# A change to a kernel

A Trainium2 kernel in Tile for eight cores. Each change is traced through the code before it is run; then its result is given, and at the end why.

## The kernel

This version passes the check below. Lines that stand in the diff are not repeated here, as marked.

~~~python
# ... lines 1 to 14 stand in the diff
    inv = 1.0 / 10000.0 ** (np.arange(0, 64, 2, dtype=np.float32) / 64)
    fr = np.outer(np.arange(1024, dtype=np.float32), inv)
    cos = np.concatenate([np.cos(fr), np.cos(fr)], -1)[:, ::2].T
# ... lines 18 to 24 stand in the diff
            for two in range(2):
                row = h * 64 + 2 * i + two
# ... lines 27 to 33 stand in the diff
    out = outs[0]
    rope_np, cst_np = _tables()
    rope_d = nc.inline_tensor(rope_np, name="rope_tab")
    cst_d = nc.inline_tensor(cst_np, name="cst_tab")
    x_d = ins[pre + "x"]
    import contextlib
# ... lines 40 to 325 stand in the diff
~~~

## The check

Each version is built for the chip and then run in the instruction-level simulator with its race detector on. The run must end, and the outputs must be finite and agree with the reference within bounds. A version can fail by a data race, a semaphore race, a deadlock, NaN or inf, wrong values, a read of memory that it has not written, or a refusal by the build. The simulator fills memory that was never written with NaN and refuses most reads of bytes that still belong to an earlier tile. Tile gives a tile its slot at its first write; tiles of one tag take their slots in the order in which the code first writes them, while other ready work may be reordered; a deadlock over slots is found when the kernel is built.

## Change 1, to the kernel above

~~~diff
--- before.py
+++ after.py
@@ -1,14 +1,15 @@
 import numpy as np
 from concourse import bass, mybir
 dt = mybir.dt
-F16, BF, F32, I32 = dt.float16, dt.bfloat16, dt.float32, dt.int32
+F16, BF, F32 = dt.float16, dt.bfloat16, dt.float32
 ACT = mybir.ActivationFunctionType
 ALU = mybir.AluOpType
-AX = mybir.AxisListType
 PSUM = bass.MemoryType.PSUM
 EPS = 1e-5
-NP_ = 8
-CHUNKS = [(0, 256), (256, 128), (384, 128)]
+NJ = 4
+OWN_POS = [0, 1, 5, 7]
+PAR_POS = [2, 3, 4, 6]
+SEGS = [(256, 256), (0, 128), (128, 128), (512, 256), (768, 128), (896, 128)]
 def input_shard_spec():
     return {"L0_attn_x": (("core_a", "core_b"), None, None)}
 def _tables():
@@ -18,7 +19,14 @@
     sin = np.concatenate([np.sin(fr), np.sin(fr)], -1)[:, ::2].T
     C = np.concatenate([cos, cos, cos, cos], 0)
     S = np.concatenate([-sin, sin, -sin, sin], 0)
-    rope = np.stack([C, S], 1).reshape(128, 2, 2, 512).transpose(2, 0, 1, 3)
+    tab = np.stack([C, S], 1)
+    rope = np.zeros((2, 128, 2, 1024), np.float32)
+    for half in range(2):
+        for t in range(4):
+            own = half * 512 + 4 * np.arange(128) + t
+            par = (1 - half) * 512 + 4 * np.arange(128) + t
+            rope[half, :, :, OWN_POS[t] * 128 : OWN_POS[t] * 128 + 128] = tab[:, :, own]
+            rope[half, :, :, PAR_POS[t] * 128 : PAR_POS[t] * 128 + 128] = tab[:, :, par]
     perm = np.zeros((128, 256), np.float32)
     for h in range(2):
         for i in range(32):
@@ -27,7 +35,7 @@
                 perm[row, h * 64 + two * 32 + i] = 1
                 perm[row, 128 + h * 64 + (1 - two) * 32 + i] = 1
     cst = np.concatenate([np.eye(128, dtype=np.float32), perm], 1)
-    return np.ascontiguousarray(rope).astype(np.float16), cst.astype(np.float16)
+    return rope.astype(np.float16), cst.astype(np.float16)
 def kernel(tc, ins, outs):
     nc = tc.nc
     pre = "L0_attn_"
@@ -40,286 +48,425 @@
     st = contextlib.ExitStack()
     with st:
         cp = st.enter_context(tc.tile_pool(name="const", bufs=1))
-        wp = st.enter_context(tc.tile_pool(name="work", bufs=3))
+        wp = st.enter_context(tc.tile_pool(name="work", bufs=4))
         pS = st.enter_context(tc.tile_pool(name="pS", bufs=2, space=PSUM))
         pO = st.enter_context(tc.tile_pool(name="pO", bufs=1, space=PSUM))
-        pM = st.enter_context(tc.tile_pool(name="pM", bufs=3, space=PSUM))
+        pM = st.enter_context(tc.tile_pool(name="pM", bufs=2, space=PSUM))
+        pY = st.enter_context(tc.tile_pool(name="pY", bufs=1, space=PSUM))
+        snd01 = cp.tile([128, 2, 128], F16, name="snd01")
+        snd2 = cp.tile([128, 1, 128], F16, name="snd2")
+        snd3 = cp.tile([128, 1, 128], F16, name="snd3")
+        rcv01 = cp.tile([128, 8, 256], F16, name="rcv01")
+        rcv2 = cp.tile([128, 8, 128], F16, name="rcv2")
+        rcv3 = cp.tile([128, 8, 128], F16, name="rcv3")
+        mine = cp.tile([128, 4, 128], BF, name="mine")
+        every = [cp.tile([128, 8, 128], BF, name=f"every{t}") for t in range(4)]
+        cc = st.enter_context(
+            tc.collective(
+                replica_groups=[list(range(8))],
+                shared_outs=[rcv01[:], rcv2[:], rcv3[:]] + [e[:] for e in every],
+                sems=7,
+            )
+        )
+        st.enter_context(tc.manual_schedule())
         def mm(o, l, r, start=True, stop=True, **kw):
             return nc.tensor.matmul(o, l, r, start=start, stop=stop, **kw)
-        def bank(dtype=F32, name="m"):
-            return pM.tile([128, 512 if dtype == F32 else 1024], dtype, name=name, tag="m")
+        def bank(tag="m", dtype=F32):
+            if tag == "m":
+                return pM.tile([128, 512 if dtype == F32 else 1024], dtype, name="bm", tag="m")
+            if tag == "pt":
+                return pY.tile([128, 512], F16, name="bpt", tag="pt")
+            return pY.tile([128, 128], F32, name=tag, tag=tag)
+        held = set()
+        def lock(name):
+            while name in held:
+                yield
+            held.add(name)
         pid = nc.sync.partition_id()
         half = nc.sync.snap(pid & 1)
+        ppid = nc.gpsimd.partition_id()
+        ph = nc.gpsimd.snap(1 - (ppid & 1))
+        pr = nc.s_assert_within(ppid >> 1, 0, 3)
         x_sb = cp.tile([128, 8, 128], BF, name="x_sb")
         cst = cp.tile([128, 384], F16, name="cst")
-        rope = cp.tile([128, 2, 2, 512], F16, name="rope")
-        x3 = x_d[0, :, :].rearrange("(g t p) d -> g p t d", g=2, p=128)
-        nc.sync.dma_start(out=x_sb[:, 0:4, :], in_=x3[bass.ds(half, 1)].squeeze(0) if False else x_d[0, bass.ds(half * 512, 512), :].rearrange("(t p) d -> p t d", p=128))
+        rope = cp.tile([128, 2, 1024], F16, name="rope")
+        xo = x_d[0, bass.ds(half * 512, 512), :].rearrange("(p t) d -> p t d", t=4)
+        xp = x_d[0, bass.ds((1 - half) * 512, 512), :].rearrange("(p t) d -> p t d", t=4)
+        nc.sync.dma_start(out=x_sb[:, 0:2, :], in_=xo[:, 0:2, :])
+        nc.sync.dma_start(out=x_sb[:, 2:4, :], in_=xp[:, 0:2, :])
         wdn = cp.tile([128, 128], BF, name="wdn")
+        nc.scalar.dma_start(out=cst[:], in_=cst_d[:, :])
         nc.scalar.dma_start(out=wdn[0:64, :], in_=ins[pre + "w_down_q"][:, :])
         nc.scalar.dma_start(out=wdn[64:128, :], in_=ins[pre + "w_down_kv"][:, :])
-        nc.scalar.dma_start(out=cst[:], in_=cst_d[:, :])
         sb2 = cp.tile([128, 2], BF, name="sb2")
-        nc.scalar.dma_start(out=sb2[:, 0:1], in_=ins[pre + "ln_scale"][:].unsqueeze(1))
-        nc.scalar.dma_start(out=sb2[:, 1:2], in_=ins[pre + "ln_bias"][:].unsqueeze(1))
-        nc.sync.dma_start(out=x_sb[:, 4:8, :], in_=x_d[0, bass.ds((1 - half) * 512, 512), :].rearrange("(t p) d -> p t d", p=128))
-        wqk = cp.tile([128, 8, 128], BF, name="wqk")
-        nc.scalar.dma_start(out=wqk[:, :, 0:64], in_=ins[pre + "w_up_q"][:, :].rearrange("(t p) c -> p t c", p=128))
-        nc.scalar.dma_start(out=wqk[:, :, 64:128], in_=ins[pre + "w_up_k"][:, :].rearrange("(t p) c -> p t c", p=128))
-        nc.sync.dma_start(out=rope[:, 0, :, :], in_=rope_d[bass.ds(half, 1), :, :, :].rearrange("o p a b -> p (o a) b"))
-        nc.sync.dma_start(out=rope[:, 1, :, :], in_=rope_d[bass.ds(1 - half, 1), :, :, :].rearrange("o p a b -> p (o a) b"))
-        wo = cp.tile([128, 1024], BF, name="wo")
-        nc.gpsimd.dma_start(out=wo[:], in_=ins[pre + "w_out"][:, :])
-        wv = cp.tile([128, 8, 128], BF, name="wv")
+        nc.gpsimd.dma_start(out=sb2[:, 0:1], in_=ins[pre + "ln_scale"][:].unsqueeze(1))
+        nc.gpsimd.dma_start(out=sb2[:, 1:2], in_=ins[pre + "ln_bias"][:].unsqueeze(1))
+        wqk = cp.tile([128, 4, 128], BF, name="wqk")
+        nc.sync.dma_start(out=wqk[:, :, 0:64], in_=ins[pre + "w_up_q"][bass.ds(half * 512, 512), :].rearrange("(t p) c -> p t c", p=128))
+        nc.sync.dma_start(out=wqk[:, :, 64:128], in_=ins[pre + "w_up_k"][bass.ds(half * 512, 512), :].rearrange("(t p) c -> p t c", p=128))
+        nc.sync.dma_start(out=x_sb[:, 4::2, :], in_=xp[:, 2:4, :])
+        nc.sync.dma_start(out=x_sb[:, 5::2, :], in_=xo[:, 2:4, :])
+        for a in range(2):
+            nc.sync.dma_start(
+                out=rope[:, :, 512 * a : 512 * a + 512],
+                in_=rope_d[bass.ds(half, 1), :, :, 512 * a : 512 * a + 512].rearrange("o p a b -> p (o a) b"),
+            )
+        cka = cp.tile([128, 8, 65], F16, name="cka")
+        nc.gpsimd.memset(cka[:, :, 64:65], 1.0)
+        wv = cp.tile([128, 4, 128], BF, name="wv")
         nc.gpsimd.memset(wv[:], 0.0)
-        wv_d = ins[pre + "w_up_v"][:, :].rearrange("(t h p) c -> h p t c", h=2, p=64)
-        nc.gpsimd.dma_start(out=wv[0:64, :, 0:64], in_=wv_d[0])
-        nc.gpsimd.dma_start(out=wv[64:128, :, 64:128], in_=wv_d[1])
-        wr = cp.tile([128, 8], BF, name="wr")
-        nc.gpsimd.dma_start(out=wr[:], in_=ins["L0_ffn_router_kernel_DE"][:, :])
-        wg = cp.tile([128, 8, 256], BF, name="wg")
-        wu = cp.tile([128, 8, 256], BF, name="wu")
-        wdw = cp.tile([128, 8, 2, 128], BF, name="wdw")
-        nc.gpsimd.dma_start(out=wg[:], in_=ins["L0_ffn_kernel_gating_EDF"][:, :, :].rearrange("e d f -> d e f"))
-        nc.gpsimd.dma_start(out=wu[:], in_=ins["L0_ffn_kernel_up_EDF"][:, :, :].rearrange("e d f -> d e f"))
-        nc.gpsimd.dma_start(out=wdw[:], in_=ins["L0_ffn_kernel_down_EFD"][:, :, :].rearrange("e (a p) d -> p e a d", p=128))
+        nhalf = cp.tile([128, 4], F32, name="nhalf")
+        nc.gpsimd.memset(nhalf[:], -0.5)
         ident = cst[:, 0:128]
         perm = cst[:, 128:384]
-        def rsqrt(o, v, n, mul, add):
-            a = wp.tile([128, n], F32, name="rs_a")
-            t = wp.tile([128, n], F32, name="rs_t")
-            nc.vector.tensor_scalar(a[:], v, mul, add, ALU.mult, ALU.add)
-            nc.vector.tensor_scalar(t[:].bitcast(I32), a[:].bitcast(I32), 1, None, ALU.logical_shift_right)
-            nc.vector.tensor_scalar(o.bitcast(I32), t[:].bitcast(I32), -1.0, float(0x5F3759DF), ALU.mult, ALU.add)
-            for _ in range(3):
-                nc.vector.tensor_mul(t[:], o, o)
-                nc.vector.scalar_tensor_tensor(t[:], t[:], -0.5, a[:], ALU.mult, ALU.mult)
-                nc.vector.scalar_tensor_tensor(o, t[:], 1.5, o, ALU.add, ALU.mult)
-        def stats(src, n, name):
-            bs = wp.tile([128, n, 6], F32, name=name + "_bs")
-            mv = wp.tile([128, n, 2], F32, name=name + "_mv")
-            for i in range(n):
-                nc.vector.bn_stats(bs[:, i, :], src(i))
-                nc.vector.bn_aggr(mv[:, i, :], bs[:, i, :])
-            return mv
-        mvx = cp.tile([128, 8, 2], F32, name="mvx")
-        rh = cp.tile([128, 8], F32, name="rh")
-        ry = cp.tile([128, 4], F32, name="ry")
-        xn = cp.tile([128, 8, 128], F16, name="xn")
-        xnT = cp.tile([128, 1024], F16, name="xnT")
-        y_sb = cp.tile([128, 4, 128], F32, name="y_sb")
         wdT = cp.tile([128, 128], F16, name="wdT")
         sbf = cp.tile([128, 2], F32, name="sbf")
         bet = cp.tile([128, 1], F32, name="bet")
         nc.vector.tensor_copy(sbf[:], sb2[:])
-        ps = bank()
+        ps = bank("m")
         mm(ps[:, 0:128], wdn[:], ident)
         wdTu = cp.tile([128, 128], BF, name="wdTu")
         nc.scalar.copy(wdTu[:], ps[:, 0:128])
-        nc.vector.tensor_scalar(wdT[:], ps[:, 0:128], sbf[:, 0:1], None, ALU.mult)
-        ps = bank()
-        mm(ps[:, 0:1], wdTu[:], sb2[:, 1:2])
-        nc.vector.tensor_copy(bet[:], ps[:, 0:1])
+        nc.vector.tensor_scalar(wdT[:], ps[:, 0:128], sbf[:, 0:1], float((1.0 + EPS) ** -0.5), ALU.mult, ALU.mult)
+        mm(ps[:, 256:257], wdTu[:], sb2[:, 1:2])
+        nc.vector.tensor_copy(bet[:], ps[:, 256:257])
+        bsx = cp.tile([128, 8, 6], F32, name="bsx")
+        mvx = cp.tile([128, 8, 2], F32, name="mvx")
+        rh = cp.tile([128, 8], F32, name="rh")
+        ry = cp.tile([128, 8], F32, name="ry")
+        xn = cp.tile([128, 8, 128], F16, name="xn")
+        xnT = cp.tile([128, 1024], F16, name="xnT")
         cT = cp.tile([128, 1024], F16, name="cT")
-        cka = cp.tile([128, 8, 65], F16, name="cka")
-        nc.gpsimd.memset(cka[:, :, 64:65], 1.0)
-        bsx = cp.tile([128, 8, 6], F32, name="bsx")
-        for g in range(2):
+        wT = cp.tile([128, 4, 256], BF, name="wT")
+        def g_stats(g):
             for i in range(4 * g, 4 * g + 4):
                 nc.vector.bn_stats(bsx[:, i, :], x_sb[:, i, :])
+            for i in range(4 * g, 4 * g + 4):
                 nc.vector.bn_aggr(mvx[:, i, :], bsx[:, i, :])
-            rsqrt(rh[:, 4 * g : 4 * g + 4], mvx[:, 4 * g : 4 * g + 4, 1], 4, 1.0 + EPS, EPS * EPS)
-            pt = bank(F16)
+            s = slice(4 * g, 4 * g + 4)
+            nc.vector.tensor_scalar(rh[:, s], mvx[:, s, 1], float(EPS * EPS / (1.0 + EPS)), None, ALU.add)
+            nc.gpsimd.tensor_tensor(rh[:, s], rh[:, s], nhalf[:, 0:4], ALU.pow)
+        def g_norm(g):
+            pt = bank("m", F16)
             for i in range(4 * g, 4 * g + 4):
                 nc.vector.tensor_scalar(xn[:, i, :], x_sb[:, i, :], mvx[:, i, 0:1], rh[:, i : i + 1], ALU.subtract, ALU.mult)
                 nc.tensor.transpose(pt[:, (i % 4) * 128 : (i % 4) * 128 + 128], xn[:, i, :], ident)
+            nc.scalar.copy(xnT[:, 512 * g : 512 * g + 512], pt[:, 0:512])
+        def g_lat(g):
             sl = slice(512 * g, 512 * g + 512)
-            nc.scalar.copy(xnT[:, sl], pt[:, 0:512])
-            pc = bank()
+            pc = bank("m")
             mm(pc[:], wdT[:], xnT[:, sl])
-            nc.vector.tensor_scalar(cT[:, sl], pc[:], bet[:, 0:1], None, ALU.add)
-            pt = bank(F16)
+            nc.scalar.activation(cT[:, sl], pc[:], ACT.Identity, bias=bet[:, 0:1])
+        def g_cka(g):
+            pt = bank("pt")
             for i in range(4):
-                nc.tensor.transpose(pt[:, i * 128 : i * 128 + 128], cT[:, 512 * g + i * 128 : 512 * g + i * 128 + 128], ident)
-            nc.scalar.copy(cka[:, 4 * g : 4 * g + 4, 0:64], pt[:, 0:512].rearrange("p (t c) -> p t c", t=4)[:, :, 64:128])
-        wT = cp.tile([128, 8, 256], BF, name="wT")
-        for j2 in range(4):
-            ps = bank()
+                c0 = 512 * g + i * 128
+                nc.tensor.transpose(pt[:, i * 128 : i * 128 + 128], cT[:, c0 : c0 + 128], ident)
+            nc.vector.tensor_copy(cka[:, 4 * g : 4 * g + 4, 0:64], pt[:, 0:512].rearrange("p (t c) -> p t c", t=4)[:, :, 64:128])
+        kT = [cp.tile([128, 1024], F16, name=f"kT{j}") for j in range(NJ)]
+        qT = [cp.tile([128, 1024], F16, name=f"qT{j}") for j in range(NJ)]
+        ntag = [0]
+        def unit(j, isk, u, eng=None, tags=("m",)):
+            lo = 64 if isk else 0
+            cs = slice(256 * u, 256 * u + 256)
+            p = bank(tags[ntag[0] % len(tags)])
+            ntag[0] += 1
+            for s in range(2):
+                mm(p[:, 256 * s : 256 * s + 256], wT[lo : lo + 64, j, 128 * s : 128 * s + 128], cT[lo : lo + 64, cs])
+            t = wp.tile([128, 2, 256], F16, name="rp", bufs=4)
+            nc.vector.tensor_mul(t[:], p[:].rearrange("p (s c) -> p s c", s=2), rope[:, :, cs])
+            (eng or nc.gpsimd).tensor_add((kT if isk else qT)[j][:, cs], t[:, 0, :], t[:, 1, :])
+        rl_all = cp.tile([128, 8, 8], F32, name="rl_all")
+        blocks = []
+        for si, (q0, C) in enumerate(SEGS):
+            for j in range(NJ):
+                nb = 4 if C == 256 else 2
+                for b in range(nb):
+                    blocks.append((si, q0, C, j, b, nb))
+        Sb, Pb, Ob, Onb = {}, {}, {}, {}
+        def QK(i):
+            if i >= len(blocks):
+                return
+            si, q0, C, j, b, nb = blocks[i]
+            S = Sb[i] = pS.tile([128, 2, 512], F32, name="S")
+            nk = 512 // C
+            for kk in range(nk):
+                kt = b * nk + kk
+                for h in range(2):
+                    r = slice(64 * h, 64 * h + 64)
+                    mm(S[:, h, kk * C : kk * C + C], kT[j][r, kt * 128 : kt * 128 + 128], qT[j][r, q0 : q0 + C])
+        def EXP(i):
+            P = Pb[i] = wp.tile([128, 2, 512], BF, name="P")
+            nc.scalar.activation(P[:], Sb.pop(i)[:], ACT.Exp, scale=0.125)
+        def PV(i):
+            si, q0, C, j, b, nb = blocks[i]
+            nk, nq = 512 // C, C // 128
+            P = Pb.pop(i)
+            if b == 0:
+                Ob[0] = pO.tile([128, 512], F32, name="O")
+            Ov = Ob[0][:, 0 : 2 * nq * 66].rearrange("p (h t c) -> p h t c", h=2, t=nq)
+            for kk in range(nk):
+                kt = b * nk + kk
+                for h in range(2):
+                    for t in range(nq):
+                        mm(
+                            Ov[:, h, t, 0:65],
+                            P[:, h, kk * C + t * 128 : kk * C + t * 128 + 128],
+                            cka[:, kt, :],
+                            start=(kt == 0 and h == 0 and t == 0),
+                            stop=(kt == 7 and h == 1 and t == nq - 1),
+                            skip_group_check=True,
+                        )
+            if b == nb - 1:
+                if j == 0:
+                    Onb[si] = wp.tile([128, nq, 512], F16, name="On", bufs=3)
+                On = Onb[si]
+                t0 = q0 // 128
+                rl = rl_all[:, t0 : t0 + nq, 2 * j : 2 * j + 2].rearrange("p t h -> p h t")
+                nc.vector.reciprocal(rl, Ov[:, :, :, 64])
+                for h in range(2):
+                    nc.vector.tensor_tensor(
+                        On[:, :, j * 128 + h * 64 : j * 128 + h * 64 + 64],
+                        Ov[:, h, :, 0:64],
+                        rl[:, h, :].unsqueeze(2).to_broadcast([128, nq, 64]),
+                        ALU.mult,
+                    )
+        wo = cp.tile([128, 512], BF, name="wo")
+        M = cp.tile([128, 4, 128], F16, name="M")
+        wr = cp.tile([128, 8], BF, name="wr")
+        wg = cp.tile([128, 8, 256], BF, name="wg")
+        wu = cp.tile([128, 8, 256], BF, name="wu")
+        wdw = cp.tile([128, 8, 2, 128], BF, name="wdw")
+        def late_loads():
+            for t in (wo[0:1, 0:1], wr[0:1, 0:1], wg[0:1, 0, 0:1], wu[0:1, 0, 0:1], wdw[0:1, 0, 0, 0:1]):
+                nc.vector.tensor_copy(t, cT[0:1, 1023:1024])
+            nc.sync.dma_start(out=wo[:], in_=ins[pre + "w_out"][:, bass.ds(half * 512, 512)])
+            wv_d = ins[pre + "w_up_v"][bass.ds(half * 512, 512), :].rearrange("(t h p) c -> h p t c", h=2, p=64)
+            nc.sync.dma_start(out=wv[0:64, :, 0:64], in_=wv_d[0])
+            nc.sync.dma_start(out=wv[64:128, :, 64:128], in_=wv_d[1])
+            nc.sync.dma_start(out=wr[:], in_=ins["L0_ffn_router_kernel_DE"][:, :])
+            nc.sync.dma_start(out=wg[:], in_=ins["L0_ffn_kernel_gating_EDF"][:, :, :].rearrange("e d f -> d e f"))
+            nc.sync.dma_start(out=wu[:], in_=ins["L0_ffn_kernel_up_EDF"][:, :, :].rearrange("e d f -> d e f"))
+            nc.sync.dma_start(out=wdw[:], in_=ins["L0_ffn_kernel_down_EFD"][:, :, :].rearrange("e (a p) d -> p e a d", p=128))
+        y_sb = cp.tile([128, 4, 128], F32, name="y_sb")
+        def build_M():
+            for t in range(4):
+                i = OWN_POS[t]
+                nc.gpsimd.tensor_scalar(ry[:, t : t + 1], mvx[:, i, 1:2], EPS, None, ALU.add)
+            nc.gpsimd.tensor_tensor(ry[:, 0:4], ry[:, 0:4], nhalf[:, 0:4], ALU.pow)
+            woT = cp.tile([128, 4, 128], BF, name="woT")
+            ps = bank("m")
+            for k in range(4):
+                mm(ps[:, k * 128 : k * 128 + 128], wo[:, k * 128 : k * 128 + 128], ident)
+            yield
+            nc.vector.tensor_copy(woT[:].rearrange("p a b -> p (a b)"), ps[:])
+            yield
+            ps = bank("m")
+            for k in range(4):
+                mm(ps[:, k * 128 : k * 128 + 128], wv[:, k, :], woT[:, k, :])
+            for t in range(4):
+                i = OWN_POS[t]
+                nc.gpsimd.tensor_scalar(y_sb[:, t, :], x_sb[:, i, :], mvx[:, i, 0:1], ry[:, t : t + 1], ALU.subtract, ALU.mult)
+            yield
+            nc.vector.tensor_copy(M[:].rearrange("p a b -> p (a b)"), ps[:])
+        def out_proj(On, t, res):
+            yield from lock("pt")
+            pt = bank("pt")
+            for j in range(NJ):
+                nc.tensor.transpose(pt[:, j * 128 : j * 128 + 128], On[:, t, j * 128 : j * 128 + 128], ident)
+            yield
+            OnT = wp.tile([128, 4, 128], F16, name="OnT")
+            nc.vector.tensor_copy(OnT[:].rearrange("p a b -> p (a b)"), pt[:])
+            held.discard("pt")
+            yield
+            yield from lock("ao")
+            ao_ps = bank("ao")
+            for j in range(NJ):
+                mm(ao_ps[:, 0:128], OnT[:, j, :], M[:, j, :], start=(j == 0), stop=(j == NJ - 1))
+            yield
+            res.append(ao_ps)
+        sem_of = {}
+        def send_partial(On, tiles, snd, rcv, sem):
+            for t in tiles:
+                res = []
+                yield from out_proj(On, t, res)
+                nc.vector.tensor_copy(snd[:, t, :], res[0][:, 0:128])
+                held.discard("ao")
+            inc = cc.remote_dma_broadcast_einops(rcv[:], snd[:].rearrange("p t d -> p (t d)"), remote_sem=cc.sems[sem], repeat="R p f -> S p R f")
+            cc.wait_inc(cc.sems[sem], inc, acquire=[rcv[:]])
+        def ln_rstd(src):
+            bs = wp.tile([128, 6], F32, name="bs", bufs=4)
+            mv = wp.tile([128, 2], F32, name="mv", bufs=6)
+            r = wp.tile([128, 1], F32, name="r", bufs=6)
+            nc.vector.bn_stats(bs[:], src)
+            nc.vector.bn_aggr(mv[:], bs[:])
+            nc.vector.tensor_scalar(r[:], mv[:, 1:2], EPS, None, ALU.add)
+            nc.gpsimd.tensor_tensor(r[:], r[:], nhalf[:, 0:1], ALU.pow)
+            return mv[:, 0:1], r[:]
+        def tail(On, ti, t, rcv_ap, wait=0):
+            for _ in range(wait):
+                yield
+            res = []
+            yield from out_proj(On, ti, res)
+            yr = wp.tile([128, 128], F32, name="yr")
+            rcv, rs = rcv_ap
+            rv = rcv[:].rearrange("p (a b) f -> p a b f", b=2)[:, bass.ds(pr, 1), bass.ds(ph, 1), rs * 128 : rs * 128 + 128]
+            nc.gpsimd.tensor_add(yr[:].unsqueeze(1).unsqueeze(1), y_sb[:, t : t + 1, :].unsqueeze(1), rv)
+            ao = wp.tile([128, 128], F32, name="ao")
+            nc.vector.tensor_add(ao[:], res[0][:, 0:128], yr[:])
+            held.discard("ao")
+            m, r = ln_rstd(ao[:])
+            yield
+            x1 = wp.tile([128, 128], F32, name="x1")
+            nc.vector.tensor_scalar(x1[:], ao[:], m, r, ALU.subtract, ALU.mult)
+            nc.vector.tensor_add(x1[:], x1[:], x_sb[:, OWN_POS[t], :])
+            m, r = ln_rstd(x1[:])
+            yield
+            th = wp.tile([128, 128], F16, name="th")
+            nc.vector.tensor_scalar(th[:], x1[:], m, r, ALU.subtract, ALU.mult)
+            yield from lock("pt")
+            pt = bank("pt")
+            nc.tensor.transpose(pt[:, 0:128], th[:], ident)
+            yield
+            tT = wp.tile([128, 128], F16, name="tT")
+            nc.vector.tensor_copy(tT[:], pt[:, 0:128])
+            held.discard("pt")
+            yield
+            yield from lock("ao")
+            pl = bank("ao")
+            mm(pl[:, 0:8], tT[:], wr[:])
+            yield
+            def gate_up(e):
+                p = bank("m")
+                for f in range(2):
+                    mm(p[:, f * 128 : f * 128 + 128], wg[:, e, f * 128 : f * 128 + 128], tT[:])
+                for f in range(2):
+                    mm(p[:, 256 + f * 128 : 384 + f * 128], wu[:, e, f * 128 : f * 128 + 128], tT[:])
+                return p
+            lg = wp.tile([128, 8], F32, name="lg")
+            nc.vector.tensor_copy(lg[:], pl[:, 0:8])
+            held.discard("ao")
+            srt = wp.tile([128, 8], F32, name="srt")
+            nc.vector.max(srt[:], lg[:])
+            nm = wp.tile([128, 1], F32, name="nm")
+            nc.vector.tensor_scalar(nm[:], srt[:, 0:1], -1.0, None, ALU.mult)
+            ex = wp.tile([128, 8], F32, name="ex")
+            sm = wp.tile([128, 1], F32, name="sm")
+            nc.scalar.activation(ex[:], srt[:], ACT.Exp, bias=nm[:, 0:1], accum_out=sm[:, 0:1])
+            yield from lock("experts")
+            pgu = gate_up(0)
+            yield
+            d = wp.tile([128, 1], F32, name="d")
+            nc.vector.reciprocal(sm[:], sm[:])
+            nc.vector.scalar_tensor_tensor(d[:], ex[:, 1:2], -1.0, sm[:], ALU.add, ALU.mult)
+            tt = wp.tile([128, 1], F32, name="tt")
+            nc.scalar.activation(tt[:], d[:], ACT.Tanh, scale=-0.5)
+            W = wp.tile([128, 8], F32, name="W")
+            acc = wp.tile([128, 128], F32, name="acc")
+            prev = None
+            for e in range(9):
+                if e < 8:
+                    tg = wp.tile([128, 256], F16, name="tg")
+                    nc.scalar.activation(tg[:], pgu[:, 0:256], ACT.Tanh, scale=0.5)
+                    nxt = gate_up(e + 1) if e < 7 else None
+                if e == 0:
+                    w2 = wp.tile([128, 2], F32, name="w2")
+                    W2 = wp.tile([128, 8], F32, name="W2")
+                    nc.vector.tensor_scalar(w2[:, 0:1], tt[:], -0.25, 0.25, ALU.mult, ALU.add)
+                    nc.vector.tensor_scalar(w2[:, 1:2], tt[:], 0.5, None, ALU.mult)
+                    nc.vector.tensor_scalar(W2[:], lg[:], srt[:, 1:2], w2[:, 0:1], ALU.is_ge, ALU.mult)
+                    nc.vector.tensor_scalar(W[:], lg[:], srt[:, 0:1], w2[:, 1:2], ALU.is_equal, ALU.mult)
+                    nc.vector.tensor_add(W[:], W[:], W2[:])
+                if prev is not None:
+                    pe_, hh_ = prev
+                    py = bank("py")
+                    for f in range(2):
+                        mm(py[:, 0:128], hh_[:, f * 128 : f * 128 + 128], wdw[:, pe_, f, :], start=(f == 0), stop=(f == 1))
+                if e < 8:
+                    nc.vector.scalar_tensor_tensor(tg[:], tg[:], 1.0, pgu[:, 0:256], ALU.add, ALU.mult)
+                    hh = wp.tile([128, 256], F16, name="hh")
+                    nc.vector.tensor_mul(hh[:], tg[:], pgu[:, 256:512])
+                if prev is not None:
+                    if pe_ == 0:
+                        nc.vector.tensor_scalar(acc[:], py[:, 0:128], W[:, 0:1], None, ALU.mult)
+                    else:
+                        nc.vector.scalar_tensor_tensor(acc[:], py[:, 0:128], W[:, pe_ : pe_ + 1], acc[:], ALU.mult, ALU.add)
+                if e < 8:
+                    prev = (e, hh)
+                    pgu = nxt
+                    yield
+            held.discard("experts")
+            m, r = ln_rstd(acc[:])
+            yield
+            nc.vector.tensor_scalar(acc[:], acc[:], m, r, ALU.subtract, ALU.mult)
+            nc.vector.tensor_add(mine[:, t, :], acc[:], x1[:])
+            sem = cc.sems[3 + t]
+            inc = cc.remote_dma_broadcast_einops(every[t][:], mine[:, t, :], remote_sem=sem, repeat="R p f -> S p R f")
+            cc.wait_inc(sem, inc, acquire=[every[t][:]])
+            ov = out[:, :, :].flatten_outer_dims().rearrange("(r p t) d -> t p r d", r=8, p=128)
+            nc.sync.dma_start(out=ov[t], in_=every[t][:])
+        g_stats(0)
+        g_norm(0)
+        for j2 in range(2):
+            ps = bank("m")
             for k in range(2):
                 mm(ps[:, k * 256 : k * 256 + 256], wqk[:, 2 * j2 + k, :], perm)
-            dst = wT[:, 2 * j2 : 2 * j2 + 2, :].rearrange("p a b -> p (a b)")
-            nc.scalar.copy(dst, ps[:])
-        kT = [cp.tile([128, 1024], F16, name=f"kT{j}") for j in range(NP_)]
-        qT = [cp.tile([128, 512], F16, name=f"qT{j}") for j in range(NP_)]
-        def rope_proj(j, lo, g, dst):
-            p1, p2 = bank(), bank()
-            rhs = cT[lo : lo + 64, 512 * g : 512 * g + 512]
-            mm(p1[:], wT[lo : lo + 64, j, 0:128], rhs)
-            mm(p2[:], wT[lo : lo + 64, j, 128:256], rhs)
-            t1 = wp.tile([128, 512], F16, name="rp1")
-            t2 = wp.tile([128, 512], F16, name="rp2")
-            nc.vector.tensor_mul(t1[:], p1[:], rope[:, g, 0, :])
-            nc.vector.tensor_mul(t2[:], p2[:], rope[:, g, 1, :])
-            eng = nc.vector if j == 0 else nc.gpsimd
-            eng.tensor_add(dst, t1[:], t2[:])
-        def build_M():
-            woT = cp.tile([128, 8, 128], BF, name="woT")
-            M = cp.tile([128, 8, 128], F16, name="M")
-            for a in range(2):
-                ps = bank()
-                for k in range(4):
-                    mm(ps[:, k * 128 : k * 128 + 128], wo[:, (4 * a + k) * 128 : (4 * a + k) * 128 + 128], ident)
-                nc.vector.tensor_copy(woT[:, 4 * a : 4 * a + 4, :].rearrange("p a b -> p (a b)"), ps[:])
-            for a in range(2):
-                ps = bank()
-                for k in range(4):
-                    mm(ps[:, k * 128 : k * 128 + 128], wv[:, 4 * a + k, :], woT[:, 4 * a + k, :])
-                nc.vector.tensor_copy(M[:, 4 * a : 4 * a + 4, :].rearrange("p a b -> p (a b)"), ps[:])
-            return M
-        mine = cp.tile([128, 4, 128], BF, name="mine")
-        rl_all = cp.tile([128, 4, 16], F32, name="rl_all")
-        M = None
-        def attn_pair(q0, C, j, On):
-            nq, nk = C // 128, 512 // C
-            t0 = q0 // 128
-            O = pO.tile([128, 512], F32, name="O")
-            Ov = O[:, 0 : 2 * nq * 66].rearrange("p (h t c) -> p h t c", h=2, t=nq)
-            for g in range(8 // nk):
-                S = pS.tile([128, 2, 512], F32, name="S")
-                P = wp.tile([128, 2, 512], BF, name="P")
-                for kk in range(nk):
-                    kt = g * nk + kk
-                    for h in range(2):
-                        r = slice(64 * h, 64 * h + 64)
-                        mm(S[:, h, kk * C : kk * C + C], kT[j][r, kt * 128 : kt * 128 + 128], qT[j][r, q0 : q0 + C])
-                nc.scalar.activation(P[:], S[:], ACT.Exp, scale=0.125)
-                for kk in range(nk):
-                    kt = g * nk + kk
-                    for h in range(2):
-                        for t in range(nq):
-                            mm(
-                                Ov[:, h, t, 0:65],
-                                P[:, h, kk * C + t * 128 : kk * C + t * 128 + 128],
-                                cka[:, kt, :],
-                                start=(kt == 0 and h == 0 and t == 0),
-                                stop=(kt == 7 and h == 1 and t == nq - 1),
-                                skip_group_check=True,
-                            )
-            rl = rl_all[:, t0 : t0 + nq, 2 * j : 2 * j + 2].rearrange("p t h -> p h t")
-            nc.vector.reciprocal(rl, Ov[:, :, :, 64])
-            for h in range(2):
-                nc.vector.tensor_tensor(
-                    On[:, 0:nq, j * 128 + h * 64 : j * 128 + h * 64 + 64],
-                    Ov[:, h, :, 0:64],
-                    rl[:, h, :].unsqueeze(2).to_broadcast([128, nq, 64]),
-                    ALU.mult,
-                )
-        def tail(q0, C, On):
-            nq = C // 128
-            t0 = q0 // 128
-            ntok = C
-            ao_ps = bank(name="ao")
-            for t in range(nq):
-                pt = bank(F16)
-                for j in range(8):
-                    nc.tensor.transpose(pt[:, j * 128 : j * 128 + 128], On[:, t, j * 128 : j * 128 + 128], ident)
-                OnT = wp.tile([128, 8, 128], F16, name="OnT")
-                nc.vector.tensor_copy(OnT[:].rearrange("p a b -> p (a b)"), pt[:])
-                for j in range(8):
-                    mm(ao_ps[:, t * 128 : t * 128 + 128], OnT[:, j, :], M[:, j, :], start=(j == 0), stop=(j == 7))
-            ao = wp.tile([128, nq, 128], F32, name="ao")
-            nc.vector.tensor_add(ao[:], ao_ps[:, 0 : nq * 128].rearrange("p (t d) -> p t d", t=nq), y_sb[:, t0 : t0 + nq, :])
-            mv = stats(lambda i: ao[:, i, :], nq, "s1")
-            r1 = wp.tile([128, nq], F32, name="r1")
-            rsqrt(r1[:], mv[:, :, 1], nq, 1.0, EPS)
-            x1 = wp.tile([128, nq, 128], F32, name="x1")
-            for t in range(nq):
-                nc.vector.tensor_scalar(x1[:, t, :], ao[:, t, :], mv[:, t, 0:1], r1[:, t : t + 1], ALU.subtract, ALU.mult)
-            nc.vector.tensor_add(x1[:], x1[:], x_sb[:, t0 : t0 + nq, :])
-            mv2 = stats(lambda i: x1[:, i, :], nq, "s2")
-            r2 = wp.tile([128, nq], F32, name="r2")
-            rsqrt(r2[:], mv2[:, :, 1], nq, 1.0, EPS)
-            th = wp.tile([128, nq, 128], F16, name="th")
-            pt = bank(F16)
-            for t in range(nq):
-                nc.vector.tensor_scalar(th[:, t, :], x1[:, t, :], mv2[:, t, 0:1], r2[:, t : t + 1], ALU.subtract, ALU.mult)
-                nc.tensor.transpose(pt[:, t * 128 : t * 128 + 128], th[:, t, :], ident)
-            tT = wp.tile([128, ntok], F16, name="tT")
-            nc.vector.tensor_copy(tT[:], pt[:, 0:ntok])
-            pl = bank(name="pl")
-            for t in range(nq):
-                mm(pl[:, t * 8 : t * 8 + 8], tT[:, t * 128 : t * 128 + 128], wr[:])
-            lg = wp.tile([128, nq, 8], F32, name="lg")
-            nc.vector.tensor_copy(lg[:], pl[:, 0 : 8 * nq].rearrange("p (t e) -> p t e", t=nq))
-            srt = wp.tile([128, nq, 8], F32, name="srt")
-            for t in range(nq):
-                nc.vector.max(srt[:, t, :], lg[:, t, :])
-            ex = wp.tile([128, nq, 8], F32, name="ex")
-            nc.vector.tensor_tensor(ex[:], srt[:], srt[:, :, 0:1].to_broadcast([128, nq, 8]), ALU.subtract)
-            nc.scalar.activation(ex[:], ex[:], ACT.Exp)
-            sm = wp.tile([128, nq], F32, name="sm")
-            nc.vector.reduce_sum(sm[:], ex[:], axis=AX.X)
-            nc.vector.reciprocal(sm[:], sm[:])
-            d = wp.tile([128, nq], F32, name="d")
-            nc.vector.scalar_tensor_tensor(d[:], ex[:, :, 1], -1.0, sm[:], ALU.add, ALU.mult)
-            z = wp.tile([128, nq], F32, name="z")
-            nc.scalar.activation(z[:], d[:], ACT.Exp)
-            w1 = wp.tile([128, nq], F32, name="w1")
-            w2 = wp.tile([128, nq], F32, name="w2")
-            nc.vector.tensor_scalar(w1[:], z[:], 2.0, 2.0, ALU.mult, ALU.add)
-            nc.vector.reciprocal(w1[:], w1[:])
-            nc.vector.tensor_mul(w2[:], w1[:], z[:])
-            W = wp.tile([128, nq, 8], F32, name="W")
-            W2 = wp.tile([128, nq, 8], F32, name="W2")
-            for t in range(nq):
-                nc.vector.tensor_scalar(W[:, t, :], lg[:, t, :], srt[:, t, 0:1], w1[:, t : t + 1], ALU.is_equal, ALU.mult)
-                nc.vector.tensor_scalar(W2[:, t, :], lg[:, t, :], srt[:, t, 1:2], w2[:, t : t + 1], ALU.is_equal, ALU.mult)
-            nc.vector.tensor_add(W[:], W[:], W2[:])
-            acc = wp.tile([128, nq, 128], F32, name="acc")
-            for e in range(8):
-                pg, pu = bank(name="pg"), bank(name="pu")
-                for f in range(2):
-                    mm(pg[:, f * ntok : f * ntok + ntok], wg[:, e, f * 128 : f * 128 + 128], tT[:])
-                    mm(pu[:, f * ntok : f * ntok + ntok], wu[:, e, f * 128 : f * 128 + 128], tT[:])
-                n2 = 2 * ntok
-                th_ = wp.tile([128, n2], F16, name="th_")
-                hh = wp.tile([128, n2], F16, name="hh")
-                nc.scalar.activation(th_[:], pg[:, 0:n2], ACT.Tanh, scale=0.5)
-                nc.vector.scalar_tensor_tensor(th_[:], th_[:], 1.0, pg[:, 0:n2], ALU.add, ALU.mult)
-                nc.vector.tensor_mul(hh[:], th_[:], pu[:, 0:n2])
-                py = bank(name="py")
-                for t in range(nq):
-                    for f in range(2):
-                        mm(py[:, t * 128 : t * 128 + 128], hh[:, f * ntok + t * 128 : f * ntok + t * 128 + 128], wdw[:, e, f, :], start=(f == 0), stop=(f == 1))
-                for t in range(nq):
-                    if e == 0:
-                        nc.vector.tensor_scalar(acc[:, t, :], py[:, t * 128 : t * 128 + 128], W[:, t, e : e + 1], None, ALU.mult)
-                    else:
-                        nc.vector.scalar_tensor_tensor(acc[:, t, :], py[:, t * 128 : t * 128 + 128], W[:, t, e : e + 1], acc[:, t, :], ALU.mult, ALU.add)
-            mv3 = stats(lambda i: acc[:, i, :], nq, "s3")
-            r3 = wp.tile([128, nq], F32, name="r3")
-            rsqrt(r3[:], mv3[:, :, 1], nq, 1.0, EPS)
-            for t in range(nq):
-                nc.vector.tensor_scalar(acc[:, t, :], acc[:, t, :], mv3[:, t, 0:1], r3[:, t : t + 1], ALU.subtract, ALU.mult)
-            nc.vector.tensor_add(mine[:, t0 : t0 + nq, :], acc[:], x1[:])
-        for ci, (q0, C) in enumerate(CHUNKS):
-            On = wp.tile([128, 2, 1024], F16, name="On")
-            for j in range(NP_):
-                if ci == 0:
-                    rope_proj(j, 0, 0, qT[j][:])
-                    rope_proj(j, 64, 0, kT[j][:, 0:512])
-                    rope_proj(j, 64, 1, kT[j][:, 512:1024])
-                    if j == 1:
-                        rsqrt(ry[:], mvx[:, 0:4, 1], 4, 1.0, EPS)
-                        for i in range(4):
-                            nc.gpsimd.tensor_scalar(y_sb[:, i, :], x_sb[:, i, :], mvx[:, i, 0:1], ry[:, i : i + 1], ALU.subtract, ALU.mult)
-                        M = build_M()
-                attn_pair(q0, C, j, On)
-            tail(q0, C, On)
-        every = cp.tile([128, 8, 512], BF, name="every")
-        with tc.collective(replica_groups=[list(range(8))], shared_outs=[every[:]], sems=1) as cc:
-            (recv,) = cc.sems
-            cc.remote_dma_broadcast_einops(every[:], mine[:].rearrange("p t d -> p (t d)"), remote_sem=recv, repeat="R p f -> S p R f")
-            cc.wait_inc(recv, 16, acquire=[every[:]])
-        ov = out[:, :, :].flatten_outer_dims().rearrange("(r t p) d -> p r t d", r=8, p=128)
-        nc.sync.dma_start(out=ov, in_=every[:].rearrange("p r (t d) -> p r t d", t=4))
+            nc.scalar.copy(wT[:, 2 * j2 : 2 * j2 + 2, :].rearrange("p a b -> p (a b)"), ps[:])
+        g_lat(0)
+        g_stats(1)
+        unit(0, False, 1, nc.vector)
+        unit(0, True, 0, nc.vector)
+        g_norm(1)
+        QK(0)
+        unit(0, True, 1, nc.vector)
+        g_lat(1)
+        QK(1)
+        g_cka(0)
+        late_loads()
+        bg = []
+        nblk = len(blocks)
+        first_unit = {0: (1, 0), 1: (0, 0), 3: (2, 0), 4: (3, 0)}
+        for i in range(nblk):
+            if i == 0:
+                unit(0, True, 2, nc.vector)
+            EXP(i)
+            QK(i + 2)
+            if i == 0:
+                unit(0, True, 3, nc.vector)
+                g_cka(1)
+            if i + 4 < nblk:
+                si, q0, C, j, b, nb = blocks[i + 4]
+                tags = ("m",)
+                if b == 0 and si in first_unit:
+                    unit(j, False, first_unit[si][0], tags=tags)
+                if si == 0:
+                    unit(j, True, b, tags=tags)
+            PV(i)
+            si, q0, C, j, b, nb = blocks[i]
+            if i == 10:
+                bg.append(build_M())
+            for g in list(bg):
+                try:
+                    next(g)
+                except StopIteration:
+                    bg.remove(g)
+            if j == NJ - 1 and b == nb - 1:
+                On = Onb[si]
+                if si == 0:
+                    bg.append(send_partial(On, (0, 1), snd01, rcv01, 0))
+                elif si in (1, 2):
+                    t = si - 1
+                    bg.append(tail(On, 0, t, (rcv01, t)))
+                elif si == 3:
+                    bg.append(send_partial(On, (0,), snd2, rcv2, 1))
+                    bg.append(tail(On, 1, 2, (rcv2, 0), wait=4))
+                elif si == 4:
+                    bg.append(send_partial(On, (0,), snd3, rcv3, 2))
+                else:
+                    bg.append(tail(On, 0, 3, (rcv3, 0)))
+        while bg:
+            for g in list(bg):
+                try:
+                    next(g)
+                except StopIteration:
+                    bg.remove(g)
~~~

### Trace

1. Hunks in order.
   - Header: `NJ = 4`, position lists and `SEGS` replace `CHUNKS`.
   - `_tables`: rope is reordered by position.
   - Pools: `work` has 4 bufs, pM has 2, and pY is new with tags `pt`, `ao`, `py`.
   - Collective: opened early with 7 sems; `rcv*` and `every*` are shared outputs; `manual_schedule` is entered.
   - Loads: x goes into permuted slots, and `w_up_q`, `w_up_k`, `w_up_v` and `w_out` are halved by core parity.
   - rsqrt: becomes GpSimd `pow`.
   - Attention: becomes a block pipeline QK/EXP/PV with background generators.
   - Tail: one token tile each, with partial sums sent to the partner core.

2. PSUM space. pS is 2 x 4096 B = 4 banks, pO 1, pM 2, so 7. The pY tiles are `[128, 512], F16` = 1024 B and two `[128, 128], F32` = 512 B each: exactly 2048 B. Packed, the total is 8 banks. If every tag takes a whole bank, it is 10 and the build refuses. The printed lines do not show whether padding applies per tile or per pool. The sizes add to one bank exactly, which fits packing, but this stays an open risk.

3. If packed, does one pY tag damage another? The Trainium skill's PSUM page says that a first matmul clears the written bits of the whole bank in its quadrants, without clearing data. The `ao` group is four matmuls over `j` with no `yield` among them, and the `py` group is two with none. TensorE matmuls run in program order, so no other start falls inside a group. The F16 transposes here do not accumulate. PE writes beside VectorE reads in that bank need bank-level ordering, which Tile's bank tracker provides within a tensor. Whether it spans tags is the same open point.

4. x placement. `xo[:, 0:2]` goes to 0,1; `xp[:, 0:2]` to 2,3; `x_sb[:, 4::2]` (4,6) gets partner tiles 2,3; `5::2` (5,7) gets own tiles 2,3. OWN_POS `[0, 1, 5, 7]` and PAR_POS `[2, 3, 4, 6]` match, and the rope table is filled at the same positions with tokens `4p + t`. Output uses `(r p t)`, the same order.

5. Segment meaning. `(256,256)` holds positions 2,3, the partner's tiles 0,1, sent in `snd01`. `(0,128)` and `(128,128)` are own 0 and 1. `(512,256)` holds position 4 (partner 2, `snd2`) and position 5 (own 2, `tail(On, 1, 2, ...)`). Position 6 is partner 3; position 7 is own 3. The receiver reads slot `(pr, ph)` = 2*(pid>>1) + 1-(pid&1), the partner. Consistent.

6. Are kT and qT written before QK reads them? Before the loop: q unit 1 (columns 256..511) and k units 0 and 1, so QK(0) and QK(1) are served. At i=0, k unit 2 precedes QK(2) and k unit 3 follows; QK(3) comes at i=1. From then, trip i makes units for block i+4, and QK reads that block at trip i+2. Block 4 (j=1, b=0) gets q unit 1 and k unit 0 at i=0, read at i=2. Segment 1 starts at block 16: q unit 0 at i=12. Segment 2 reuses unit 0. Segment 3 gets unit 2, segment 4 unit 3, segment 5 reuses it. `cka` tiles 4..7 are written by `g_cka(1)` at i=0; PV(2) first reads kt 4.

7. Slots of `m` (2). `unit` ends its tile's reads inside itself. `build_M` holds one across a yield. An expert trip holds `pgu` and `nxt`; every reader of `pgu` is issued before the yield, leaving one held. `lock("experts")` admits one tail, and `build_M`, started at i=10, is over by about i=13, before the first tail at i=23. Three are never live.

8. Slots of `pt` and `ao` (1 each). `held` covers each from write to last read. `out_proj` gives `pt` back before asking for `ao`; a tail asks for `experts` after giving `ao` back. There is no hold-and-wait cycle. `On` has 3 slots: segment 3 first writes at i=35, long after segment 0's partial ended near i=21; segments 4 and 5 follow the early transposes of tails 1 and 2.

9. Is `rcv` waited on before it is read? Segment 0's send starts at i=15 and issues broadcast and `wait_inc(..., acquire=[rcv[:]])` at about i=21; the first reading tail starts at i=23. `snd2` takes four steps from i=48, or so, barring lock delay. Its tail spends `wait=4` and then needs three more steps for `out_proj` before the `rv` read. `snd3` precedes segment 5's tail by eight blocks. Each of the 7 semaphores serves one broadcast. Every core sends before it waits on that semaphore, so cores do not block each other in a circle.

10. Numerics. Old `rh` = (v(1+EPS)+EPS²)^-0.5. New: (v+EPS²/(1+EPS))^-0.5, with (1+EPS)^-0.5 folded into `wdT`; the bias uses unscaled `wdTu`. Equal. Router: `tt` = tanh(-d/2), w2 = 0.25-0.25tt = sigmoid(d)/2; the top one gets w2+0.5tt = 0.25+0.25tt, the old w1. `is_ge` on the second value includes the top, so the sum is right. `d` uses `ex[:, 1:2]` and the reciprocal of `accum_out`. M is built from half the heads, and the residual `y_sb` is added once, by the owner.

11. Operands. No GpSimd instruction touches PSUM: `yr` adds `y_sb` and `rcv`, both in SBUF. `late_loads` copies from `cT` column 1023, written by `g_lat(1)` earlier; each following DMA except the two into `wv` overwrites its touched tile. `wv` is zeroed before its two loads. FFN weights move from the GpSimd queue to sync. A cast there would be refused, since the skill's DMA page gives casts only to GpSimd. The input dtypes are not printed; the x and attention weights already loaded uncast into BF, and `out` is written from BF.

12. Weighing. Layout, pipeline order, semaphores and numerics close. What remains open is the packing of pY's three tags (H, or a bank conflict) and the unseen FFN dtype (H). The riskiest new access is the dynamic read of `rcv`, closed by `acquire=[rcv[:]]` issued earlier. The version is expected to pass, with a build refusal over PSUM as the main alternative.

Verdict before the run: it passes the check (chance of passing: 66 in 100).

### Result

The version was refused by the build.

~~~text
ValueError: Not enough space for pool "pY" with 6 kb per partition, max_allocated=0 in MemoryType.PSUM. There was 1 banks left
Pool allocated at kernel.py:67
~~~

## Trying a fix

Step 2 names this case. The 6 kb are the `pt`, `ao` and `py` tags of "pY", each a padded 2 KiB bank; the 1 bank left is 8 minus 4, 1 and 2. They need one tag and one lock, taken around `py` too.

~~~diff
--- before.py
+++ after.py
@@ -76,6 +76,6 @@
                 return pM.tile([128, 512 if dtype == F32 else 1024], dtype, name="bm", tag="m")
             if tag == "pt":
-                return pY.tile([128, 512], F16, name="bpt", tag="pt")
-            return pY.tile([128, 128], F32, name=tag, tag=tag)
+                return pY.tile([128, 512], F16, name="bpt", tag="y")
+            return pY.tile([128, 128], F32, name=tag, tag="y")
         held = set()
         def lock(name):
@@ -271,5 +271,5 @@
             nc.vector.tensor_copy(M[:].rearrange("p a b -> p (a b)"), ps[:])
         def out_proj(On, t, res):
-            yield from lock("pt")
+            yield from lock("y")
             pt = bank("pt")
             for j in range(NJ):
@@ -278,7 +278,7 @@
             OnT = wp.tile([128, 4, 128], F16, name="OnT")
             nc.vector.tensor_copy(OnT[:].rearrange("p a b -> p (a b)"), pt[:])
-            held.discard("pt")
-            yield
-            yield from lock("ao")
+            held.discard("y")
+            yield
+            yield from lock("y")
             ao_ps = bank("ao")
             for j in range(NJ):
@@ -292,5 +292,5 @@
                 yield from out_proj(On, t, res)
                 nc.vector.tensor_copy(snd[:, t, :], res[0][:, 0:128])
-                held.discard("ao")
+                held.discard("y")
             inc = cc.remote_dma_broadcast_einops(rcv[:], snd[:].rearrange("p t d -> p (t d)"), remote_sem=cc.sems[sem], repeat="R p f -> S p R f")
             cc.wait_inc(cc.sems[sem], inc, acquire=[rcv[:]])
@@ -315,5 +315,5 @@
             ao = wp.tile([128, 128], F32, name="ao")
             nc.vector.tensor_add(ao[:], res[0][:, 0:128], yr[:])
-            held.discard("ao")
+            held.discard("y")
             m, r = ln_rstd(ao[:])
             yield
@@ -325,5 +325,5 @@
             th = wp.tile([128, 128], F16, name="th")
             nc.vector.tensor_scalar(th[:], x1[:], m, r, ALU.subtract, ALU.mult)
-            yield from lock("pt")
+            yield from lock("y")
             pt = bank("pt")
             nc.tensor.transpose(pt[:, 0:128], th[:], ident)
@@ -331,7 +331,7 @@
             tT = wp.tile([128, 128], F16, name="tT")
             nc.vector.tensor_copy(tT[:], pt[:, 0:128])
-            held.discard("pt")
-            yield
-            yield from lock("ao")
+            held.discard("y")
+            yield
+            yield from lock("y")
             pl = bank("ao")
             mm(pl[:, 0:8], tT[:], wr[:])
@@ -346,5 +346,5 @@
             lg = wp.tile([128, 8], F32, name="lg")
             nc.vector.tensor_copy(lg[:], pl[:, 0:8])
-            held.discard("ao")
+            held.discard("y")
             srt = wp.tile([128, 8], F32, name="srt")
             nc.vector.max(srt[:], lg[:])
@@ -366,4 +366,6 @@
             prev = None
             for e in range(9):
+                if prev is not None:
+                    yield from lock("y")
                 if e < 8:
                     tg = wp.tile([128, 256], F16, name="tg")
@@ -392,4 +394,5 @@
                     else:
                         nc.vector.scalar_tensor_tensor(acc[:], py[:, 0:128], W[:, pe_ : pe_ + 1], acc[:], ALU.mult, ALU.add)
+                    held.discard("y")
                 if e < 8:
                     prev = (e, hh)
~~~

One tag makes pY 1 bank, so the total is 8. Lock `y` covers each tile from first write to last read. An expert trip takes it before `gate_up(e + 1)`, so only `pgu` waits with it, and no holder of `y` asks for `experts`: no circle. The sends still precede the tails that read their data. What remains is whatever the refusal hid: operand rules, the remote sends and the dynamic read of `rcv`. Chance of passing: 66 in 100.

The patched version passed the check.

The run confirms that one tag fits the space and that the locks hold in the simulator; the patched version was not run on a chip. It cures the fault and gives up the overlap of transposes, `ao` and `py` groups held in separate slots. "They need one tag and one lock" is too strong: one tag with one lock is enough, but not shown to be the only way. No run tested a lock hunk alone. "Lock `y` covers each tile from first write to last read" is too wide: the `pt` tiles of `g_cka` take no lock. Each is written and read inside one call, and both calls come before any background generator starts, so the locks are not needed there.

## Why change 1 failed

The language pads every PSUM tile to whole banks and, without `offset=`, gives each tag its own slots, so small tiles of separate tags are not packed together. Before the change every small PSUM tile came from pM under the one tag `m` with 3 bufs. With 4 banks of pS and 1 of pO that made exactly 8, however many names the tiles had.

On a chip. The build refuses this version, so no program exists and nothing reaches a chip.

The trace in hindsight. Step 2 went wrong. It computed both totals, 8 and 10, then said "The printed lines do not show whether padding applies per tile or per pool" and took "The sizes add to one bank exactly, which fits packing" as support. Padding goes by PSUM tile and separate tags have separate slots, so the pool lines and the three `tag=` values in `bank` already decided it. The 2048 B match is no evidence of packing.

Step 3 then reasoned from packing, which this version never has, and step 12 left the refusal as an alternative.

Step 9 dates segment 0's send and the first tail by the trips that append them, i=15 and i=23, and step 7 does the same for the tail. The append stands after the loop over `bg`, so each is first advanced one trip later: the send issues its broadcast at i=22 and the tail takes its first step at i=24. The order that the two steps argue from still holds.

Step 8 says that `held` covers each `pt` tile, but `g_cka` takes its `pt` tiles without a lock. Both calls end before any generator runs, so its conclusion does not change.

Step 11 treats the attention weights as already loaded uncast, but `w_out` and `w_up_v` also came on the GpSimd queue before this change. The patched version keeps their sync loads and passes, so this did no harm.

To carry over. When a change adds PSUM tags without `offset=`, count one full 2 KiB bank per buffer for each tag whose tile fits in a bank, add the other pools open at the same time, and compare with 8; tiles of such separate tags do not share a bank, even when their bytes add up to exactly one.
